# A change to a kernel

A Trainium2 kernel in raw Bass. Each change is traced through the code before it is run; then its result is given, and at the end why.

## The inputs

From the reference program:

~~~python
kernel_name = 'mk_xattn_ffn_d2_seqx_r8_fd5d6e'
~~~

The reference program's inputs, by name, type and shape:

~~~text
x: float32 [64, 64, 128]
ctx_1024: float32 [64, 64, 128]
mask_BxS2_fk1: float32 [64, 64]
mask_BxS2_if1: int32 [64, 64]
L0_xattn_Wq: float32 [128, 1024]
L0_xattn_Wkv: float32 [128, 2048]
L0_xattn_Wo: float32 [1024, 128]
L0_xattn_bo: float32 [128]
L0_ffn_gate_w: float32 [8, 128]
L0_ffn_W1: float32 [8, 192, 128]
L0_ffn_W2: float32 [8, 128, 96]
L0_ffn_Ws1: float32 [384, 128]
L0_ffn_Ws2: float32 [128, 192]
L1_xattn_Wq: float32 [128, 128]
L1_xattn_Wk: float32 [128, 128]
L1_xattn_Wv: float32 [128, 128]
L1_xattn_Wo: float32 [128, 128]
L1_xattn_bo: float32 [128]
L1_ffn_Wg: float32 [8, 128]
L1_ffn_W1: float32 [8, 341, 128]
L1_ffn_W2: float32 [8, 341, 128]
L1_ffn_W3: float32 [8, 128, 341]
~~~

## The kernel

This version passes the check below. Parts that the changes do not touch are left out, as marked.

~~~python
from contextlib import ExitStack
import numpy as np
import concourse.bass as bass
from concourse import mybir
F32 = mybir.dt.float32
F32R = mybir.dt.float32r
I32 = mybir.dt.int32
U32 = mybir.dt.uint32
ALU = mybir.AluOpType
ACT = mybir.ActivationFunctionType
AX_X = mybir.AxisListType.X
P = 128
B, S, D = 64, 64, 128
TOK = B * S
TILES = TOK // P
GROUPS = TILES // 2
GT = 2 * P
GB = GT // S
HEADS = 16
HP = HEADS // 2
# ... lines 21 to 23 left out
E = 8
# ... lines 25 to 33 left out
NT = 2 * TOK // P + E - 1
ROW = D + 2
# ... lines 36 to 39 left out
EPS = 1e-5
NEG = -1e30
MASK_TOL = 1e-8 + 1e-5
class Step:
    def __init__(self, first, reg=None, per=0):
        self.first, self.reg, self.per = first, reg, per
    def times(self, m, add=0):
        c = self.first * m + add
        return c if self.reg is None or not self.per * m else self.reg * (self.per * m) + c
    def plus(self, n):
        return Step(self.first + n, self.reg, self.per)
    def halved(self, add=0):
        c = (self.first + add) // 2
        return c if self.reg is None else self.reg * (self.per // 2) + c
    @property
    def parity(self):
        return self.first % 2
class Turn(Step):
# ... lines 58 to 60 left out
        self.bank = first % banks
    def earlier(self, add=0):
        c = self.first // self.banks + add
        return c if self.reg is None else self.reg * (self.per // self.banks) + c
class Slots:
    def __init__(self, base, sizes, has, first_body, last_body, banks):
        self.sizes, self.has, self.banks, self.before = sizes, has, banks, {}
        for g in range(first_body, last_body + 1):
            self.before[g] = base
            base += sum(n for k, n in sizes if has(g, k))
        self.end = base
        self.per_body = sum(n for _, n in sizes)
        assert 2 * self.per_body % banks == 0
    def turn(self, g, part, n=0):
        k = self.before[g.first] + n
        for name, size in self.sizes:
            if name == part:
                break
            if self.has(g.first, name):
                k += size
        return Turn(k, g.reg, self.per_body * g.per, self.banks)
def has_attn(g, part):
    return {"ln": 0 <= g + 2 < GROUPS, "X": 0 <= g + 1 < GROUPS, "QKa": 0 <= g + 1 < GROUPS,
            "QKb": 0 <= g + 1 < GROUPS, "Va": 0 <= g + 1 < GROUPS, "Vb": 0 <= g + 1 < GROUPS, "S": 0 <= g < GROUPS, "PTodd": 1 <= g <= GROUPS,
            "Wo": 1 <= g <= GROUPS, "tail": 1 <= g <= GROUPS, "PTeven": 0 <= g < GROUPS}[part]
def has_ffn(g, part):
# ... lines 87 to 120 stand in the diff
        v = load(tile, n) if load else None
        return lambda t: v[t.first - tile.first]
# ... lines 123 to 135 left out
def build(nc, x, ctxT, maskT, mask_rows, imask_rows, wa, woa, boa, wfa, wfo,
          wbg, wob, bob, wfb, wfbo, cosT, sinT, hm, vm, cz, rc, rows_d, y_d, out, upto=4):
    phases = range(min(upto, 3))
    with ExitStack() as ctx:
        def sb(name, shape, dt=F32):
            return ctx.enter_context(nc.sbuf_tensor(name, shape, dt))
        def ps(name, shape):
            return ctx.enter_context(nc.psum_tensor(name, shape, F32))
        def sem(name):
            return ctx.enter_context(nc.semaphore(name))
        xs = sb("xs", [P, TILES, D])
        ident = sb("ident", [P, P])
# ... lines 148 to 151 left out
        mhalf = sb("mhalf", [P, 2])
# ... lines 153 to 160 left out
        sml_h = sb("sml_h", [P, 5 * D + 2 * E], F32R)
        sml_l = sb("sml_l", [P, 5 * D + 2 * E], F32R)
# ... lines 163 to 166 left out
        xn = sb("xn", [P, 2, D])
# ... lines 168 to 171 left out
        xh = sb("xh", [P, 2, GT], F32R)
        xl = sb("xl", [P, 2, GT], F32R)
# ... lines 174 to 177 left out
        kT = sb("kT", [P, 2, HP, GT])
# ... lines 179 to 190 left out
        yT = sb("yT", [P, GT])
        lg = sb("lg", [P, 2, E])
        top = sb("top", [P, 2, E])
# ... lines 194 to 199 stand in the diff
        cum = sb("cum", [P, 2, 3, E])
        rankb = sb("rankb", [P, 2, E])
        prod = sb("prod", [P, 2, 2, E])
        slotf = sb("slotf", [P, 2, 2])
        slot = sb("slot", [P, 2, 4], I32)
# ... lines 205 to 219 left out
        oT1 = v[:, 1, 1, GT:2 * GT]
        hbuf = sm[:].rearrange("p a h q -> p (a h q)")[:, 0:4 * CH0].rearrange("p (n c) -> p n c", n=4)
        flat = pT[:].rearrange("p a h q -> p (a h q)")
# ... lines 223 to 232 stand in the diff
        yl = [t[:].rearrange("p a h t -> p (a h t)").rearrange("p (n c) -> p n c", n=TILES) for t in (qT, kT)]
        hT = qT[:, 0].rearrange("p h t -> p (h t)")[:, 0:1024].rearrange("p (n c) -> p n c", n=2)
        (rc_number, rc_first, rc_pad, rc_padnum, rc_edge, rc_upto, rc_tile, rc_unused, rc_before, rc_ones) = (
# ... lines 236 to 255 left out
        s.ln_stats = sem("ln_stats")
        s.var_ready = sem("var_ready")
        s.rstd_ready = sem("rstd_ready")
        s.xn_ready = sem("xn_ready")
# ... lines 260 to 289 left out
        s.dve_waited = sem("dve_waited")
        s.pool_waited = sem("pool_waited")
        s.gate_step = sem("gate_step")
        s.gate_exp_in = sem("gate_exp_in")
        s.gate_exp = sem("gate_exp")
# ... lines 295 to 304 stand in the diff
        s.scattered1 = sem("scattered1")
        s.counted = sem("counted")
# ... lines 307 to 324 left out
        def full(k):
            return ring_full[k.banks][k.bank]
        def free(k):
            return ring_free[k.banks][k.bank]
# ... lines 329 to 332 left out
        scattered = [s.scattered0, s.scattered1]
# ... lines 334 to 340 left out
        if upto < 4:
            wchunks = wchunks[:7]
# ... lines 343 to 353 stand in the diff
            return turn_of(ph, g, "Va", u) if u < 2 else turn_of(ph, g, "Vb", u - 2)
        block = ctx.enter_context(nc.Block())
        @block.sync
        def _(sp):
            def load_w(c):
                if c >= 2:
                    sp.wait_ge(s.w_split, c - 1)
                src, _, _, n = wchunks[c]
                sp.dma_start(wst[:, c % 2, 0:n], src).then_inc(w_landed[c % 2], 16)
            def loads(ph, g):
                if not has_attn(g.first, "ln"):
                    return
                p, a = g.parity, ph // 2 * GROUPS
                if g.first >= 0 or ph:
                    sp.wait_ge(s.cl_ready, g.times(1, a + 1))
                    sp.wait_ge(s.bias_ready, g.times(1, a + 1))
                sp.dma_start(cst[:, p, :], ctxT[:, bass.ds(g.times(GT, 2 * GT), GT)]).then_inc(ctx_in[p], 16)
                rows = mask_rows if ph == 0 else imask_rows
                dst = mrow[:, p, :] if ph == 0 else mrow[:, p, :].bitcast(I32)
                sp.dma_start(dst, rows[0:1, bass.ds(g.times(GT, 2 * GT), GT)].broadcast_to([P, GT])
                             ).then_inc(mrow_in[p], 16)
            xd = x.rearrange("(t p) d -> p t d", p=P)
            sp.dma_start(xs[:, 0:4, :], xd[:, 0:4, :]).then_inc(s.x_first, 16)
# ... lines 377 to 381 left out
            for dst, src in ((bo[0][:], boa), (bo[1][:], bob), (qmask[0:S, :], maskT), (qmask[S:P, :], maskT)):
                sp.dma_start(dst, src).then_inc(s.misc_in, 16)
            loads(0, Step(-1))
            sp.dma_start(xs[:, 4:TILES, :], xd[:, 4:TILES, :]).then_inc(s.x_rest, 16)
            load_w(4)
            load_w(5)
            for dst, src in ((ropec[:], cosT), (ropes[:], sinT), (headmask[:], hm), (causal[:], cz), (vmask[:], vm),
                             (wob_sb[:], wob), (w2a[:], wfo), (w2b[:], wfbo), (rcs[:], rc)):
# ... lines 390 to 404 stand in the diff
            sp.wait_ge(s.pads_stored, E * 16)
            def load_rows(j, base):
                if not has_expert(j.first, "U"):
                    return
                if j.first >= 4:
                    sp.wait_ge(s.e_numbered, j.times(1, -3))
                sp.dma_start(xt[:, j.first % 4, :], rows_d[bass.ds(base(j), P), :]).then_inc(row_in[j.first % 4], 16)
# ... lines 412 to 419 left out
            part = TILES // 4
# ... lines 421 to 431 left out
        def _(pool):
# ... lines 433 to 441 left out
            def rstd_of(ph, g):
                n = ph * GROUPS + 2
                pool.wait_ge(s.ln_stats, g.times(1, n + 1))
                pool.sem_inc(s.pool_waited, 1)
                nc.gpsimd.tensor_scalar(var[:, :], mv[:, :, 1], EPS, None, ALU.add).then_inc(s.var_ready, 1)
                pool.wait_ge(s.var_ready, g.times(1, n + 1))
                nc.gpsimd.tensor_tensor(rstd[:, :], var[:, :], mhalf[:, 0:2], ALU.pow).then_inc(s.rstd_ready, 1)
            def over_keys(t, p):
                return t[:, p, :].unsqueeze(2).broadcast_to([P, HEADS, S])
            def centre(tile, p):
                pool.wait_ge(s.maxed, tile + 1)
                t = sm[:, p].rearrange("p h (b k) -> p (h b) k", b=2)
                nc.gpsimd.tensor_tensor(t, t, over_keys(mx, p), ALU.subtract).then_inc(s.centred, 1)
            def normalise(tile, p):
                pool.wait_ge(s.sum_ready, tile + 1)
                t = sm[:, p].rearrange("p h (b k) -> p (h b) k", b=2)
                nc.gpsimd.tensor_tensor(t, t, over_keys(rinv, p), ALU.mult).then_inc(s.probs, 1)
            def attn_body(ph, g):
                f, n = g.first, ph // 2 * TILES
                if has_attn(f, "PTodd"):
# ... lines 462 to 467 stand in the diff
                    for u, dst in enumerate((qr, kT[:, (f + 1) % 2, 0, :])):
                        k = qk_turn(ph, g, u)
                        pool.wait_ge(free(k), k.earlier(1))
                        nc.gpsimd.tensor_tensor(dst, rope_t[:, 2 * u, :], rope_t[:, 2 * u + 1, :],
                                                ALU.add).then_inc(s.rope_done, 1)
                if has_attn(f, "S"):
# ... lines 474 to 489 stand in the diff
                            scatter(slot[:, b, 2 * t + k:2 * t + k + 1], rows[:, b, t, k, :], scattered[b])
            def expert_body(j, _):
                if has_expert(j.first, "Y"):
                    b = (j.first - 3) % 4
                    pool.wait_ge(s.e_copied, j.times(1, -2))
                    pool.sem_inc(s.pool_waited, 1)
                    nc.gpsimd.indirect_dma_start(y_d, bass.IndirectOffsetOnAxis(ap=idb[:, b:b + 1], axis=0),
# ... lines 497 to 506 stand in the diff
            run_tiles(pool, expert_body)
        @block.scalar
        def _(act):
            def take(k):
                act.wait_ge(full(k), k.earlier(1))
                return ST[:, k.bank, :]
            def copy(o, i):
                return nc.scalar.activation(o, i, ACT.Copy)
            def split_high(c):
                _, h, _, n = wchunks[c]
                act.wait_ge(w_landed[c % 2], 16 * (c // 2 + 1))
                copy(h, wst[:, c % 2, 0:n]).then_inc(s.w_high, 1)
            def x_high(ph, g):
                k = turn_of(ph, g, "X")
                copy(xh[:, (g.first + 1) % 2, :], take(k)[:, 0:GT]).then_inc(s.xh_ready, 1)
# ... lines 522 to 545 left out
            def attn_body(ph, g):
# ... lines 547 to 549 left out
                if has_attn(f, "X"):
                    b = (f + 1) % 2
                    x_high(ph, g)
                    act.wait_ge(ctx_in[b], g.plus(1).halved(a) * 16 + 16)
                    copy(ch[:, b, :], cst[:, b, :]).then_inc(s.ch_ready, 1)
# ... lines 555 to 558 left out
                if has_attn(f, "QKb") and ph == 0:
# ... lines 560 to 565 stand in the diff
                    values(g, 0)
                if has_attn(f, "Wo"):
                    k = turn_of(ph, g, "Wo")
                    nc.scalar.activation(yT[:, :], take(k)[:, 0:GT], ACT.Identity, bias=bo[ph // 2][:, 0:1]
                                         ).then_inc(free(k), 1)
                if has_attn(f, "Vb") and ph == 0:
                    values(g, 1)
# ... lines 573 to 578 stand in the diff
                f, lay = g.first, ph // 2
# ... lines 580 to 585 left out
                for j in range(nj):
# ... lines 587 to 592 left out
                    if has_ffn(f, "Tp" if j == 0 else "T0"):
# ... lines 594 to 596 left out
                            act.wait_ge(s.out_done, before)
# ... lines 598 to 611 stand in the diff
                    copy(xh[:, (f + 1) % 2, 0:P], take(EXPERT.turn(j, "X"))[:, 0:P]).then_inc(s.row_high, 1)
                if has_expert(f, "U"):
# ... lines 614 to 616 left out
                if has_expert(f, "H"):
# ... lines 618 to 620 left out
                    copy(hT[0:BL1, (f - 1) % 2, 0:BN1 * P], take(k)[0:BL1, 0:BN1 * P]).then_inc(free(k), 1)
            def gate_exp(lay, g):
                act.wait_ge(s.gate_exp_in, g.times(1, lay * GROUPS + 2))
                nc.scalar.activation(ex[:], ex[:], ACT.Exp).then_inc(s.gate_exp, 1)
            for c in range(2):
# ... lines 626 to 633 stand in the diff
            V = nc.vector
            def take(k):
                dve.wait_ge(full(k), k.earlier(1))
                return ST[:, k.bank, :]
            def split_low(c):
                _, h, l, n = wchunks[c]
                dve.wait_ge(s.w_high, c + 1)
                V.tensor_tensor(l, wst[:, c % 2, 0:n], h.bitcast(F32), ALU.subtract).then_inc(s.w_split, 1)
            def ln_stats(ph, g):
                f, n = g.first, ph * GROUPS + 2
                if f == -2:
                    if ph == 0:
                        dve.wait_ge(s.x_first, 16)
                    elif ph % 2:
                        last = turn_of(ph - 1, Step(GROUPS), "tail", 2 - (ph + 1) // 2)
                        dve.wait_ge(free(last), last.earlier(1))
                    else:
                        dve.wait_ge(s.x_added, TILES * (ph // 2) + 1)
                if f == 0 and ph == 0:
                    dve.wait_ge(s.x_rest, 16)
                for t in range(2):
                    V.bn_stats(stats[:, t, :], xs[:, bass.ds(g.times(2, 4 + t), 1), :].rearrange("p a d -> p (a d)")
                               ).then_inc(s.bn_done, 1)
                dve.wait_ge(s.bn_done, g.times(2, 2 * n + 2))
                dve.sem_inc(s.dve_waited, 1)
                V.bn_aggr(mv[:, 0, :], stats[:, 0, :])
                V.bn_aggr(mv[:, 1, :], stats[:, 1, :]).then_inc(s.ln_stats, 1)
            def ln_norm(ph, g):
# ... lines 662 to 672 stand in the diff
                k = turn_of(ph, g, "X")
                b = (g.first + 1) % 2
                dve.wait_ge(s.xh_ready, g.times(1, ph * GROUPS + 2))
                V.tensor_tensor(xl[:, b, :], take(k)[:, 0:GT], xh[:, b, :].bitcast(F32), ALU.subtract
                                ).then_inc(free(k), 1)
            def mask_and_max(ph, tile, g, p):
                b = g.parity
                dve.wait_ge(s.scores, tile + 1)
                dve.wait_ge(s.bias_ready, g.times(1, ph // 2 * GROUPS + 1))
                V.scalar_tensor_tensor(out=sm[:, p], in0=SC.rearrange("p a (h k) -> p (a h) k", h=4),
                                       scalar=float((DH0, DH1)[ph // 2]) ** -0.5,
                                       in1=bias[:, b, p * P:(p + 1) * P].unsqueeze(1).broadcast_to([P, HP, P]),
                                       op0=ALU.mult, op1=ALU.add).then_inc(s.masked, 1)
# ... lines 686 to 701 left out
            def masks(ph, g):
# ... lines 703 to 706 left out
                done = [0]
# ... lines 708 to 750 left out
            def attn_body(ph, g):
# ... lines 752 to 755 left out
                if has_attn(f, "X"):
                    x_low(ph, g)
                    dve.wait_ge(s.ch_ready, g.times(1, a + 2))
                    V.tensor_tensor(cl[:, b, :], cst[:, b, :], ch[:, b, :].bitcast(F32), ALU.subtract
# ... lines 760 to 765 stand in the diff
                    if ph == 0:
                        for u in range(4):
                            k = qk_turn(0, g, 2 * u + 1)
                            V.tensor_copy(kT[:, b, 2 * u:2 * u + 2, :], take(k).rearrange("p (h t) -> p h t", h=2)
                                          ).then_inc(free(k), 1)
                    else:
                        if f >= 0:
                            dve.wait_ge(s.rope_done, g.times(2, 2))
                        for u in range(2):
                            k = qk_turn(ph, g, u)
                            i = take(k)
                            for r, tab in enumerate((ropec, ropes)):
                                ins = V.tensor_tensor(
                                    rope_t[:, 2 * u + r, :].rearrange("p (b k) -> p b k", b=GB),
                                    i[:, r * GT:(r + 1) * GT].rearrange("p (b k) -> p b k", b=GB),
                                    tab[:, :].unsqueeze(1).broadcast_to([P, GB, S]), ALU.mult)
                            ins.then_inc(free(k), 1)
# ... lines 783 to 788 stand in the diff
                    sum_inverse(ph, g.times(2, n), g, 0)
                if has_attn(f, "Va"):
                    if ph == 0:
                        values(g, 0)
# ... lines 793 to 798 stand in the diff
                    values(g, 1)
                if has_attn(f, "tail"):
                    for u in range((2, 1)[ph // 2]):
                        k = turn_of(ph, g, "tail", u)
                        n_t = (1, 2)[ph // 2]
                        xg = xs[:, bass.ds(g.times(2, u - 2), n_t), :]
                        V.tensor_tensor(xg, take(k)[:, 0:n_t * D].rearrange("p (t d) -> p t d", t=n_t), xg, ALU.add
# ... lines 806 to 811 stand in the diff
                lay = ph // 2
                n0 = lay * GROUPS + 1
                k = turn_of(ph, g, "L")
                V.tensor_copy(lg[:], take(k)[:, 0:2 * E].rearrange("p (t e) -> p t e", t=2)
                              ).then_inc(free(k), 1)
                dve.wait_ge(free(k), k.earlier(1))
                dve.sem_inc(s.dve_waited, 1)
# ... lines 819 to 843 left out
            def gate_link(g, n0):
                done = [0]
                def step(ins):
                    done[0] += 1
                    ins.then_inc(s.gate_step, 1)
                    dve.wait_ge(s.gate_step, g.times(GATE_STEPS, n0 * GATE_STEPS + done[0]))
                return step
            def ffn_body(ph, g):
# ... lines 852 to 858 left out
                for j in range(nj):
# ... lines 860 to 878 left out
                    if (j == 1 and has_ffn(f, "Tp")) or (j == cn + 1 and has_ffn(f, "T0")):
# ... lines 880 to 882 left out
                        V.tensor_tensor(xt, AO[:, 1 if j == 1 else 0, 0:D], xt, ALU.add).then_inc(s.x_added, 1)
                    if f >= 0 and has_ffn(f, "X") and j == 1:
                        step = gate_top(ph, g)
                    if f >= 0 and has_ffn(f, "X") and j == 2:
                        gate_weights(ph, g, step)
                    if has_ffn(f, "ln") and j == 0:
# ... lines 889 to 914 stand in the diff
                    step(ins)
                    V.tensor_tensor(ex2[:], top[:, :, 0:2], top[:, :, 0:1].broadcast_to([P, 2, 2]), ALU.subtract
                                    ).then_inc(s.route_exp_in, 1)
# ... lines 918 to 921 left out
                    step(V.tensor_tensor(hot[:], iota8[:, :].unsqueeze(1).unsqueeze(1).broadcast_to([P, 2, 2, E]),
                                         topf[:, :, 0:2].unsqueeze(3).broadcast_to([P, 2, 2, E]), ALU.is_equal))
# ... lines 924 to 946 stand in the diff
                def step(ins):
                    done[0] += 1
                    ins.then_inc(s.table_step, 1)
                    dve.wait_ge(s.table_step, done[0])
# ... lines 951 to 978 left out
            def expert_body(j, _):
# ... lines 980 to 995 left out
                if has_expert(f, "U"):
# ... lines 997 to 1002 left out
                    V.scalar_tensor_tensor(out=hbuf[:, f % 4, 0:CH1], in0=GY[:, f % 2, 512:512 + CH1],
                                           scalar=xt[:, f % 4, D:D + 1], in1=ub[:, f % 2, 0:CH1],
                                           op0=ALU.mult, op1=ALU.mult).then_inc(s.e_hidden, 1)
            def add_places():
                part = TILES // 4
                for c in range(4):
                    dve.wait_ge(y_in[c], 32)
                    for k in range(2):
                        xc = xs[:, c * part:(c + 1) * part, :]
                        V.tensor_tensor(xc, xc, yl[k][:, c * part:(c + 1) * part, :], ALU.add).then_inc(s.added, 1)
                        dve.wait_ge(s.added, 2 * c + k + 1)
            dve.sem_inc(s.x_added, 1)
# ... lines 1015 to 1017 left out
            dve.wait_ge(s.misc_in, MISC)
# ... lines 1019 to 1030 stand in the diff
        @block.tensor
        def _(pe):
            T = nc.tensor
            def bank(k):
                if k.reg is not None or k.first >= k.banks:
                    pe.wait_ge(free(k), k.earlier())
                return ST[:, k.bank, :]
            def taken(k):
                pe.wait_ge(free(k), k.earlier(1))
            def waited():
                pe.sem_inc(s.pe_waited, 1)
            def split_product(o, wh, wl, mh, ml):
                T.matmul(o, wh, ml, start=True, stop=False)
                T.matmul(o, wh, mh, start=False, stop=False)
                return T.matmul(o, wl, mh, start=False, stop=True)
            def turn_x(ph, g):
                k = turn_of(ph, g, "X")
# ... lines 1048 to 1055 stand in the diff
                for u in turns:
                    k = qk_turn(ph, g, u)
# ... lines 1058 to 1060 left out
                    if u == 1:
                        pe.wait_ge(s.cl_ready, g.times(1, ph // 2 * GROUPS + 2))
# ... lines 1063 to 1149 left out
            def project_out(ph, g):
# ... lines 1151 to 1162 left out
                ins.then_inc(full(k), 1)
            def turn_back(ph, g):
                taken(turn_of(ph, g, "Wo"))
                for t in range(2):
                    if ph == 0 or t == 0:
                        k = turn_of(ph, g, "tail", t)
                        o = bank(k)
                    a = 0 if ph == 0 else t * P
# ... lines 1171 to 1176 stand in the diff
                    turn_x(ph, g)
                if has_attn(f, "S"):
# ... lines 1179 to 1186 left out
                    project_v(ph, g, (0, 1))
                if has_attn(f, "PTodd"):
# ... lines 1189 to 1194 stand in the diff
                    project_out(ph, g)
                if has_attn(f, "Vb") and ph == 0:
                    project_v(ph, g, (1,))
                if has_attn(f, "PTeven"):
# ... lines 1199 to 1204 stand in the diff
                k = turn_of(ph, g, "L")
                o = bank(k)
                taken(turn_of(ph, g, "X"))
                b, a = (g.first + 1) % 2, 5 * D + ph // 2 * E
                for t in range(2):
                    ins = split_product(o[:, t * E:(t + 1) * E], xh[:, b, t * P:(t + 1) * P], xl[:, b, t * P:(t + 1) * P],
                                        sml_h[:, a:a + E], sml_l[:, a:a + E])
                ins.then_inc(full(k), 1)
            def ffn_body(ph, g):
# ... lines 1214 to 1255 left out
            pe.wait_ge(s.w_split, 4)
            for ph in phases:
# ... lines 1258 to 1278 stand in the diff
                    k = EXPERT.turn(j, "X")
                    o = bank(k)
                    b = (f + 1) % 4
                    pe.wait_ge(row_in[b], Turn(f + 1, j.reg, j.per, 4).earlier(1) * 16)
                    T.transpose(o[:, 0:P], xt[:, b, 0:D], ident[:, :]).then_inc(full(k), 1)
# ... lines 1284 to 1293 left out
                if has_expert(f, "H"):
# ... lines 1295 to 1299 left out
                    ins.then_inc(full(k), 1)
# ... lines 1301 to 1310 left out
            def experts(tile, n):
                _, r = nc.values_load_multi_w_load_instructions(
                    tab_e[0:1, bass.ds(tile.times(1), n)], engines=[mybir.EngineType.PE], min_val=0,
# ... lines 1314 to 1320 stand in the diff
NAMES = ("x ctx_1024 mask_BxS2_fk1 mask_BxS2_if1 L0_xattn_Wq L0_xattn_Wkv L0_xattn_Wo L0_xattn_bo L0_ffn_gate_w "
         "L0_ffn_W1 L0_ffn_W2 L0_ffn_Ws1 L0_ffn_Ws2 L1_xattn_Wq L1_xattn_Wk L1_xattn_Wv L1_xattn_Wo L1_xattn_bo "
# ... lines 1323 to 1366 left out
def kernel(**inputs):
# ... lines 1368 to 1375 left out
    rows_d = nc.dram_tensor("rows_d", (E * REG, ROW), F32, kind="Internal").ap()
    y_d = nc.dram_tensor("y_d", (YROWS, D), F32, kind="Internal").ap()
# ... lines 1378 to 1380 left out
~~~

## The check

Each version is built for the chip and then run in the instruction-level simulator with its race detector on. The run must end, and the outputs must be finite and agree with the reference within bounds. A version can fail by a data race, a semaphore race, a deadlock, NaN or inf, wrong values, a read of memory that it has not written, or a refusal by the build. The simulator fills memory that was never written with NaN and refuses most reads of bytes that still belong to an earlier tile.

## Change 1, to the kernel above

~~~diff
--- before.py
+++ after.py
@@ -87,34 +87,38 @@
     return {"ln": 0 <= g + 2 < GROUPS, "X": 0 <= g + 1 < GROUPS, "Tp": 1 <= g <= GROUPS,
             "T0": 0 <= g < GROUPS, "L": 0 <= g + 1 < GROUPS, "T": 0 <= g < GROUPS}[part]
 def has_route(g, part):
-    return 0 <= g + 2 < GROUPS if part == "ln" else 0 <= g + 1 < GROUPS
+    gates, ranks = 0 <= g - 2 < GROUPS, 0 <= g - 3 < GROUPS
+    return {"gates": gates, "ranks": ranks, "Xr": gates, "LR": gates or ranks}[part]
+def has_attn_route(g, part):
+    return has_route(g, part) if part in ("Xr", "LR") else has_attn(g, part)
 def has_expert(j, part):
     return {"X": 0 <= j + 1 < NT, "U": 0 <= j < NT, "H": 0 <= j - 1 < NT, "O": 0 <= j - 2 < NT,
             "Y": 0 <= j - 3 < NT}[part]
 RING = (4, 2)
+LAST_BODY = (GROUPS, GROUPS, GROUPS + 2)
+LOOP_FIRST, LOOP_PAIRS = (1, 1, 3), (6, 6, 5)
 SLOTS = []
 for _ph in range(3):
     _lay = _ph // 2
     if _ph % 2 == 0:
         _sizes = [("X", 1), ("QKa", (6, 2)[_lay]), ("PTodd", 2), ("QKb", (2, 0)[_lay]), ("Va", (2, 1)[_lay]),
-                  ("Wo", 1), ("Vb", (2, 0)[_lay]), ("PTeven", 2), ("tail", (2, 1)[_lay])]
+                  ("Xr", _lay), ("Wo", 1), ("Vb", (2, 0)[_lay]), ("PTeven", 2), ("tail", (2, 1)[_lay]), ("LR", _lay)]
     else:
         _sizes = [("X", 1), ("Tp", 1), ("T0", 1), ("L", 1), ("T", 2 * CHN0 - 2)]
-    SLOTS.append(Slots(SLOTS[_ph - 2].end if _lay else 0, _sizes, (has_attn, has_ffn)[_ph % 2], -2, GROUPS,
-                       RING[_ph % 2]))
-ROUTE = Slots(SLOTS[1].end, [("X", 1), ("L", 1), ("R", 1)], has_route, -2, GROUPS, RING[1])
-EXPERT = Slots(ROUTE.end, [("X", 1), ("H", 1)], has_expert, -1, NT + 2, RING[1])
-LOOP_FIRST, LOOP_PAIRS = 1, 6
+    SLOTS.append(Slots(SLOTS[_ph - 2].end if _lay else 0, _sizes, (has_attn_route, has_ffn)[_ph % 2], -2,
+                       LAST_BODY[_ph], RING[_ph % 2]))
+EXPERT = Slots(SLOTS[1].end, [("X", 1), ("H", 1)], has_expert, -1, NT + 2, RING[1])
 TILE_FIRST, TILE_UNROLL = 5, 8
 TILE_TURNS = (NT - 1 - TILE_FIRST) // TILE_UNROLL
 TILE_END = TILE_FIRST + TILE_TURNS * TILE_UNROLL
-def run_bodies(eng, first, body):
-    for g in range(first, LOOP_FIRST):
+def run_bodies(eng, first, body, ph):
+    start, pairs = LOOP_FIRST[ph], LOOP_PAIRS[ph]
+    for g in range(first, start):
         body(Step(g))
-    with eng.Fori(0, LOOP_PAIRS) as i:
+    with eng.Fori(0, pairs) as i:
         for p in range(2):
-            body(Step(LOOP_FIRST + p, i, 2))
-    for g in range(LOOP_FIRST + 2 * LOOP_PAIRS, GROUPS + 1):
+            body(Step(start + p, i, 2))
+    for g in range(start + 2 * pairs, LAST_BODY[ph] + 1):
         body(Step(g))
 def run_tiles(eng, body, load=None):
     def values(tile, n):
@@ -194,6 +198,10 @@
         topi = sb("topi", [P, 2, E], U32)
         topf = sb("topf", [P, 2, E])
         rcs = sb("rcs", [P, RC_END])
+        stats_r = sb("stats_r", [P, 2, 6])
+        mv_r = sb("mv_r", [P, 2, 2])
+        var_r = sb("var_r", [P, 2])
+        rstd_r = sb("rstd_r", [P, 2])
         ex2 = sb("ex2", [P, 2, 2])
         hot = sb("hot", [P, 2, 2, E])
         both = sb("both", [P, 2, E])
@@ -223,10 +231,10 @@
         th = flat[:, 0:2 * CH0].rearrange("p (n c) -> p n c", n=2)
         ub = kT[:, 0].rearrange("p h t -> p (h t)")[:, 0:2 * CH0].rearrange("p (n c) -> p n c", n=2)
         vf = v[:].rearrange("p a b c -> p (a b c)")
-        rows = vf[:, 0:8 * ROW].rearrange("p (b t k c) -> p b t k c", b=2, t=2, k=2)
+        rows = kT[:, 0].rearrange("p h t -> p (h t)")[:, GT:GT + 8 * ROW].rearrange("p (b t k c) -> p b t k c", b=2, t=2, k=2)
         xt = vf[:, 8 * ROW:12 * ROW].rearrange("p (n c) -> p n c", n=4)
         yb = vf[:, 12 * ROW:12 * ROW + 4 * D].rearrange("p (n c) -> p n c", n=4)
-        padr = vf[:, 12 * ROW + 4 * D:20 * ROW + 4 * D].rearrange("p (e c) -> p e c", e=E)
+        padr = kT[:, 1].rearrange("p h t -> p (h t)")[:, GT:GT + 8 * ROW].rearrange("p (e c) -> p e c", e=E)
         cmp = flat[:, 2 * CH0:2 * CH0 + NTAB * (E + 7)]
         tj, te, tb, used, alt, tab_e, tab_b = (cmp[:, NTAB * (E + i):NTAB * (E + i + 1)] for i in range(7))
         tab_e, tab_b = tab_e.bitcast(I32), tab_b.bitcast(I32)
@@ -295,10 +303,17 @@
         s.w_ready = sem("w_ready")
         s.stored = sem("stored")
         s.pads_zero = sem("pads_zero")
+        s.r_bn_done = sem("r_bn_done")
+        s.r_stats = sem("r_stats")
+        s.r_var = sem("r_var")
+        s.r_rstd = sem("r_rstd")
+        s.r_xn_ready = sem("r_xn_ready")
+        s.r_xh_ready = sem("r_xh_ready")
         s.choices = sem("choices")
         s.route_exp_in = sem("route_exp_in")
         s.route_exp = sem("route_exp")
         s.route_step = sem("route_step")
+        s.place_step = sem("place_step")
         s.rows_ready = sem("rows_ready")
         s.rows_copied = sem("rows_copied")
         s.scattered0 = sem("scattered0")
@@ -343,11 +358,11 @@
         def chunks_at(ph, g):
             if ph == 0 and g in (-2, 0):
                 return [2, 3] if g else [4, 5, 6]
-            if ph == 2 and g in (14, 15, 16) and upto == 4:
-                return [7 + 2 * (g - 14), 8 + 2 * (g - 14)]
+            if ph == 2 and g in (-2, -1, 0):
+                return [11 + 2 * g, 12 + 2 * g]
             return []
         def turn_of(ph, g, part, n=0):
-            return (SLOTS + [ROUTE])[ph].turn(g, part, n)
+            return SLOTS[ph].turn(g, part, n)
         def qk_turn(ph, g, u):
             return turn_of(ph, g, "QKa", u) if u < 6 else turn_of(ph, g, "QKb", u - 6)
         def v_turn(ph, g, u):
@@ -390,15 +405,17 @@
                 sp.dma_start(dst, src).then_inc(s.later_in, 16)
             loads(0, Step(0))
             load_w(6)
-            run_bodies(sp, 1, lambda g: loads(0, g))
+            run_bodies(sp, 1, lambda g: loads(0, g), 0)
             if upto > 2:
                 if upto == 4:
                     load_w(7)
                     load_w(8)
-                run_bodies(sp, -2, lambda g: loads(2, g))
-                if upto == 4:
-                    for c in range(9, 13):
-                        load_w(c)
+                for g in range(-2, 1):
+                    loads(2, Step(g))
+                    if g >= -1:
+                        load_w(2 * g + 11)
+                        load_w(2 * g + 12)
+                run_bodies(sp, 1, lambda g: loads(2, g), 2)
             sp.wait_ge(s.tables, 1)
             for p in range(2):
                 sp.wait_ge(scattered[p], GROUPS // 2 * 4 * 16)
@@ -462,6 +479,8 @@
                     normalise(g.times(2, n - 1), 1)
                 if has_attn(f, "ln"):
                     rstd_of(ph, g)
+                if ph and has_route(f, "gates"):
+                    rstd_r_of(g)
                 if has_attn(f, "S"):
                     centre(g.times(2, n), 0)
                 if has_attn(f, "X") and ph == 2:
@@ -474,16 +493,22 @@
                     normalise(g.times(2, n), 0)
                 if has_attn(f, "S"):
                     centre(g.times(2, n + 1), 1)
+                if ph:
+                    scatter_rows(g)
             def scatter(index, row, done):
                 nc.gpsimd.indirect_dma_start(rows_d, bass.IndirectOffsetOnAxis(ap=index, axis=0), row, None
                                              ).then_inc(done, 16)
-            def route_body(g):
-                if has_route(g.first, "ln"):
-                    rstd_of(3, g)
-                if has_route(g.first, "X"):
-                    b = (g.first + 1) % 2
-                    pool.wait_ge(s.rows_copied, g.times(1, 2))
-                    pool.wait_ge(s.rows_ready, g.times(1, 2))
+            def rstd_r_of(g):
+                pool.wait_ge(s.r_stats, g.times(1, -1))
+                pool.sem_inc(s.pool_waited, 1)
+                nc.gpsimd.tensor_scalar(var_r[:, :], mv_r[:, :, 1], EPS, None, ALU.add).then_inc(s.r_var, 1)
+                pool.wait_ge(s.r_var, g.times(1, -1))
+                nc.gpsimd.tensor_tensor(rstd_r[:, :], var_r[:, :], mhalf[:, 0:2], ALU.pow).then_inc(s.r_rstd, 1)
+            def scatter_rows(g):
+                if has_route(g.first, "ranks"):
+                    b = (g.first - 3) % 2
+                    pool.wait_ge(s.rows_copied, g.times(1, -2))
+                    pool.wait_ge(s.rows_ready, g.times(1, -2))
                     pool.sem_inc(s.pool_waited, 1)
                     for t in range(2):
                         for k in range(2):
@@ -497,10 +522,9 @@
                                                  yb[:, b, :], None).then_inc(e_stored[b], 16)
             for ph in phases:
                 if ph % 2 == 0:
-                    run_bodies(pool, -2, lambda g: attn_body(ph, g))
+                    run_bodies(pool, -2, lambda g: attn_body(ph, g), ph)
                 else:
-                    run_bodies(pool, -2, lambda g: rstd_of(ph, g) if has_ffn(g.first, "ln") else None)
-            run_bodies(pool, -2, route_body)
+                    run_bodies(pool, -2, lambda g: rstd_of(ph, g) if has_ffn(g.first, "ln") else None, ph)
             pool.wait_ge(s.pads_ready, 1)
             for e in range(E):
                 scatter(padi[:, e:e + 1], padr[:, e, :], s.pads_stored)
@@ -560,6 +584,8 @@
                     queries(g, (3,))
                 if has_attn(f, "PTodd"):
                     out_high(ph, g.times(2, n - 1), 1)
+                if ph and has_route(f, "gates"):
+                    route_high(g)
                 if has_attn(f, "S"):
                     exp(g.times(2, n), 0)
                 if has_attn(f, "Va") and ph == 0:
@@ -573,6 +599,8 @@
                 if has_attn(f, "PTeven"):
                     probs_turned(ph, g, "PTeven", 0)
                     out_high(ph, g.times(2, n), 0)
+                if ph and has_route(f, "gates"):
+                    route_exp(g)
                 for c in chunks_at(ph, f if g.reg is None else None):
                     split_high(c)
             def ffn_body(ph, g):
@@ -598,14 +626,14 @@
                         copy(hT[0:bl, (j + 1) % 2, 0:bn * P], i[0:bl, 0:bn * P]).then_inc(free(turned), 1)
                     if j == 2 and has_ffn(f, "X") and f >= 0:
                         gate_exp(lay, g)
-            def route_body(g):
-                b = (g.first + 1) % 2
-                if has_route(g.first, "X"):
-                    x_high(3, g)
-                    act.wait_ge(s.xn_ready, g.times(1, 3 * GROUPS + 2))
-                    copy(rows[:, b, :, 1, 0:D], rows[:, b, :, 0, 0:D]).then_inc(s.rows_copied, 1)
-                    act.wait_ge(s.route_exp_in, g.times(1, 2))
-                    nc.scalar.activation(ex2[:], ex2[:], ACT.Exp).then_inc(s.route_exp, 1)
+            def route_high(g):
+                b = g.parity
+                copy(xh[:, b, :], take(turn_of(2, g, "Xr"))[:, 0:GT]).then_inc(s.r_xh_ready, 1)
+                act.wait_ge(s.r_xn_ready, g.times(1, -1))
+                copy(rows[:, b, :, 1, 0:D], rows[:, b, :, 0, 0:D]).then_inc(s.rows_copied, 1)
+            def route_exp(g):
+                act.wait_ge(s.route_exp_in, g.times(1, -1))
+                nc.scalar.activation(ex2[:], ex2[:], ACT.Exp).then_inc(s.route_exp, 1)
             def expert_body(j, _):
                 f = j.first
                 if has_expert(f, "X"):
@@ -626,8 +654,7 @@
                 split_high(c)
             act.wait_ge(s.misc_in, MISC)
             for ph in phases:
-                run_bodies(act, -2, lambda g: (attn_body, ffn_body)[ph % 2](ph, g))
-            run_bodies(act, -2, route_body)
+                run_bodies(act, -2, lambda g: (attn_body, ffn_body)[ph % 2](ph, g), ph)
             run_tiles(act, expert_body)
         @block.vector
         def _(dve):
@@ -662,11 +689,8 @@
                 n = ph * GROUPS + 2
                 dve.wait_ge(s.rstd_ready, g.times(1, n + 1))
                 dve.wait_ge(s.ln_stats, g.times(1, n + 1))
-                if ph == 3 and g.first >= 0:
-                    b = g.parity
-                    dve.wait_ge(scattered[b], g.halved() * 64 + 64)
                 for t in range(2):
-                    ins = V.tensor_scalar(rows[:, g.parity, t, 0, 0:D] if ph == 3 else xn[:, t, :], xs[:, bass.ds(g.times(2, 4 + t), 1), :].rearrange("p a d -> p (a d)"),
+                    ins = V.tensor_scalar(xn[:, t, :], xs[:, bass.ds(g.times(2, 4 + t), 1), :].rearrange("p a d -> p (a d)"),
                                           mv[:, t, 0:1], rstd[:, t:t + 1], ALU.subtract, ALU.mult)
                 ins.then_inc(s.xn_ready, 1)
             def x_low(ph, g):
@@ -760,6 +784,8 @@
                                     ).then_inc(s.cl_ready, 1)
                 if has_attn(f, "ln"):
                     ln_stats(ph, g)
+                if ph and has_route(f, "gates"):
+                    route_stats(g)
                 if has_attn(f, "S"):
                     mask_and_max(ph, g.times(2, n), g, 0)
                 if has_attn(f, "X"):
@@ -783,6 +809,8 @@
                     masks(ph, g)
                 if has_attn(f, "ln"):
                     ln_norm(ph, g)
+                if ph and has_route(f, "gates"):
+                    route_norm(g)
                 if has_attn(f, "PTodd"):
                     out_low(ph, g.times(2, n - 1), 1)
                 if has_attn(f, "S"):
@@ -793,6 +821,8 @@
                     else:
                         place_values(g)
                         place_queries(g)
+                if ph and has_route(f, "gates"):
+                    route_low(g)
                 if has_attn(f, "S"):
                     mask_and_max(ph, g.times(2, n + 1), g, 1)
                 if has_attn(f, "Vb") and ph == 0:
@@ -806,6 +836,8 @@
                                         ).then_inc(free(k), 1)
                 if has_attn(f, "PTeven"):
                     out_low(ph, g.times(2, n), 0)
+                if ph and has_route(f, "LR"):
+                    route(g)
                 for c in chunks_at(ph, f if g.reg is None else None):
                     split_low(c)
             def gate_top(ph, g):
@@ -889,26 +921,58 @@
                         ln_stats(ph, g)
                     if has_ffn(f, "ln") and j == 1:
                         ln_norm(ph, g)
-            ROUTE_STEPS = 11
-            def route_link(g):
+            PLACE_STEPS, ROUTE_STEPS = 2, 8
+            def route_link(counter, steps, g, ahead):
                 done = [0]
                 def step(ins):
                     done[0] += 1
-                    ins.then_inc(s.route_step, 1)
-                    dve.wait_ge(s.route_step, g.times(ROUTE_STEPS, ROUTE_STEPS + done[0]))
+                    ins.then_inc(counter, 1)
+                    dve.wait_ge(counter, g.times(steps, ahead * steps + done[0]))
                 return step, done
-            def route_body(g):
+            def route_stats(g):
+                for t in range(2):
+                    V.bn_stats(stats_r[:, t, :], xs[:, bass.ds(g.times(2, t - 4), 1), :].rearrange("p a d -> p (a d)")
+                               ).then_inc(s.r_bn_done, 1)
+                dve.wait_ge(s.r_bn_done, g.times(2, -2))
+                dve.sem_inc(s.dve_waited, 1)
+                V.bn_aggr(mv_r[:, 0, :], stats_r[:, 0, :])
+                V.bn_aggr(mv_r[:, 1, :], stats_r[:, 1, :]).then_inc(s.r_stats, 1)
+            def route_norm(g):
+                b = g.parity
+                dve.wait_ge(s.r_rstd, g.times(1, -1))
+                dve.wait_ge(s.r_stats, g.times(1, -1))
+                if g.first >= 4:
+                    dve.wait_ge(scattered[b], g.halved(-4) * 64)
+                for t in range(2):
+                    ins = V.tensor_scalar(rows[:, b, t, 0, 0:D],
+                                          xs[:, bass.ds(g.times(2, t - 4), 1), :].rearrange("p a d -> p (a d)"),
+                                          mv_r[:, t, 0:1], rstd_r[:, t:t + 1], ALU.subtract, ALU.mult)
+                ins.then_inc(s.r_xn_ready, 1)
+            def route_low(g):
+                k = turn_of(2, g, "Xr")
+                b = g.parity
+                dve.wait_ge(s.r_xh_ready, g.times(1, -1))
+                V.tensor_tensor(xl[:, b, :], take(k)[:, 0:GT], xh[:, b, :].bitcast(F32), ALU.subtract).then_inc(free(k), 1)
+            def route(g):
                 f = g.first
-                b = (f + 1) % 2
-                if has_route(f, "X"):
-                    x_low(3, g)
-                if has_route(f, "ln"):
-                    ln_stats(3, g)
-                if has_route(f, "X"):
-                    step, done = route_link(g)
-                    k = turn_of(3, g, "L")
-                    V.tensor_copy(lg[:], take(k)[:, 0:2 * E].rearrange("p (t e) -> p t e", t=2)).then_inc(free(k), 1)
-                    dve.wait_ge(free(k), k.earlier(1))
+                k = turn_of(2, g, "LR")
+                i = take(k)
+                if has_route(f, "gates"):
+                    ins = V.tensor_copy(lg[:], i[:, 0:2 * E].rearrange("p (t e) -> p t e", t=2))
+                if has_route(f, "ranks"):
+                    ins = V.tensor_tensor(rankb[:], i[:, 2 * E:4 * E].rearrange("p (t e) -> p t e", t=2),
+                                          rc_first.unsqueeze(1).broadcast_to([P, 2, E]), ALU.add)
+                ins.then_inc(free(k), 1)
+                dve.wait_ge(free(k), k.earlier(1))
+                if has_route(f, "ranks"):
+                    step, done = route_link(s.place_step, PLACE_STEPS, g, -3)
+                    step(V.tensor_tensor(prod[:], hot[:], rankb[:].unsqueeze(2).broadcast_to([P, 2, 2, E]), ALU.mult))
+                    step(V.tensor_reduce(slotf[:], prod[:], AX_X, ALU.add))
+                    V.tensor_copy(slot[:, 1 - g.parity, :], slotf[:].rearrange("p t k -> p (t k)")).then_inc(s.rows_ready, 1)
+                    assert done[0] == PLACE_STEPS
+                if has_route(f, "gates"):
+                    b = g.parity
+                    step, done = route_link(s.route_step, ROUTE_STEPS, g, -2)
                     dve.sem_inc(s.dve_waited, 1)
                     for t in range(2):
                         ins = V.max(top[:, t, :], lg[:, t, :])
@@ -924,23 +988,13 @@
                     step(V.tensor_tensor(both[:], hot[:, :, 0, :], hot[:, :, 1, :], ALU.add))
                     step(V.tensor_tensor(cum[:, b, 1, :], cum[:, 1 - b, 2, :], both[:, 0, :], ALU.add))
                     V.tensor_tensor(cum[:, b, 2, :], cum[:, b, 1, :], both[:, 1, :], ALU.add).then_inc(s.choices, 1)
-                    dve.wait_ge(s.route_exp, g.times(1, 2))
+                    V.tensor_copy(rows[:, b, :, :, D + 1],
+                                  rc_number.rearrange("p (t k) -> p t k", k=2)[:, bass.ds(g.times(2, -4), 2), :])
+                    dve.wait_ge(s.route_exp, g.times(1, -1))
                     step(V.tensor_reduce(gs[:, :], ex2[:], AX_X, ALU.add))
                     step(V.reciprocal(gr[:, :], gs[:, :]))
                     V.scalar_tensor_tensor(out=rows[:, b, :, :, D], in0=ex2[:], scalar=0.5,
                                            in1=gr[:, :].unsqueeze(2).broadcast_to([P, 2, 2]), op0=ALU.mult, op1=ALU.mult)
-                    V.tensor_copy(rows[:, b, :, :, D + 1],
-                                  rc_number.rearrange("p (t k) -> p t k", k=2)[:, bass.ds(g.times(2, 2), 2), :])
-                if has_route(f, "ln"):
-                    ln_norm(3, g)
-                if has_route(f, "X"):
-                    k = turn_of(3, g, "R")
-                    step(V.tensor_tensor(rankb[:], take(k)[:, 0:2 * E].rearrange("p (t e) -> p t e", t=2),
-                                         rc_first.unsqueeze(1).broadcast_to([P, 2, E]), ALU.add))
-                    dve.sem_inc(free(k), 1)
-                    step(V.tensor_tensor(prod[:], hot[:], rankb[:].unsqueeze(2).broadcast_to([P, 2, 2, E]), ALU.mult))
-                    step(V.tensor_reduce(slotf[:], prod[:], AX_X, ALU.add))
-                    V.tensor_copy(slot[:, b, :], slotf[:].rearrange("p t k -> p (t k)")).then_inc(s.rows_ready, 1)
                     assert done[0] == ROUTE_STEPS
             def make_tables():
                 done = [0]
@@ -1019,12 +1073,12 @@
             for ph in phases:
                 if ph == 1:
                     dve.wait_ge(s.later_in, LATER)
-                run_bodies(dve, -2, lambda g: (attn_body, ffn_body)[ph % 2](ph, g))
-            V.memset(cum[:], 0.0)
-            V.memset(padr[:], 0.0).then_inc(s.pads_zero, 1)
-            dve.wait_ge(s.pads_zero, 1)
-            V.tensor_copy(padr[:, :, D + 1], rc_padnum).then_inc(s.pads_zero, 1)
-            run_bodies(dve, -2, route_body)
+                if ph == 2:
+                    V.memset(cum[:], 0.0)
+                    V.memset(padr[:], 0.0).then_inc(s.pads_zero, 1)
+                    dve.wait_ge(s.pads_zero, 1)
+                    V.tensor_copy(padr[:, :, D + 1], rc_padnum).then_inc(s.pads_zero, 1)
+                run_bodies(dve, -2, lambda g: (attn_body, ffn_body)[ph % 2](ph, g), ph)
             make_tables()
             run_tiles(dve, expert_body)
             add_places()
@@ -1048,8 +1102,7 @@
                 o = bank(k)
                 pe.wait_ge(s.xn_ready, g.times(1, ph * GROUPS + 2))
                 for t in range(2):
-                    i = xn[:, t, :] if ph < 3 else rows[:, (g.first + 1) % 2, t, 0, 0:D]
-                    ins = T.transpose(o[:, t * P:(t + 1) * P], i, ident[:, :])
+                    ins = T.transpose(o[:, t * P:(t + 1) * P], xn[:, t, :], ident[:, :])
                 ins.then_inc(full(k), 1)
             def project_qk(ph, g, turns):
                 b = (g.first + 1) % 2
@@ -1171,6 +1224,31 @@
                     ins = T.transpose(o[:, a:a + P], yT[:, t * P:(t + 1) * P], ident[:, :])
                     if ph == 0 or t == 1:
                         ins.then_inc(full(k), 1)
+            def turn_rows(g):
+                k = turn_of(2, g, "Xr")
+                o = bank(k)
+                pe.wait_ge(s.r_xn_ready, g.times(1, -1))
+                for t in range(2):
+                    ins = T.transpose(o[:, t * P:(t + 1) * P], rows[:, g.parity, t, 0, 0:D], ident[:, :])
+                ins.then_inc(full(k), 1)
+            def route(g):
+                f, b = g.first, g.parity
+                k = turn_of(2, g, "LR")
+                o = bank(k)
+                if has_route(f, "ranks"):
+                    pe.wait_ge(s.choices, g.times(1, -2))
+                    for t in range(2):
+                        a = (2 + t) * E
+                        T.matmul(o[:, a:a + E], rc_before, both[:, t, :], start=True, stop=False)
+                        ins = T.matmul(o[:, a:a + E], rc_ones, cum[:, 1 - b, 1, :] if t else cum[:, b, 2, :],
+                                       start=False, stop=True)
+                if has_route(f, "gates"):
+                    taken(turn_of(2, g, "Xr"))
+                    a = 5 * D + E
+                    for t in range(2):
+                        ins = split_product(o[:, t * E:(t + 1) * E], xh[:, b, t * P:(t + 1) * P],
+                                            xl[:, b, t * P:(t + 1) * P], sml_h[:, a:a + E], sml_l[:, a:a + E])
+                ins.then_inc(full(k), 1)
             def attn_body(ph, g):
                 f = g.first
                 if has_attn(f, "X"):
@@ -1189,6 +1267,8 @@
                     weight_values(ph, g, "PTodd", g.plus(-1), 1)
                 if has_attn(f, "S"):
                     scores(ph, g, 1)
+                if ph and has_route(f, "gates"):
+                    turn_rows(g)
                 if has_attn(f, "Va") and ph == 0:
                     project_v(ph, g, (0,))
                 if has_attn(f, "Wo"):
@@ -1199,6 +1279,8 @@
                     turn_probs(ph, g, "PTeven", g, 0)
                 if has_attn(f, "tail"):
                     turn_back(ph, g)
+                if ph and has_route(f, "LR"):
+                    route(g)
                 if has_attn(f, "PTeven"):
                     weight_values(ph, g, "PTeven", g, 0)
             def logits(ph, g):
@@ -1258,21 +1340,7 @@
                 if ph == 1:
                     pe.wait_ge(s.w_split, 7)
                     pe.wait_ge(s.later_in, LATER)
-                run_bodies(pe, -2, lambda g: (attn_body, ffn_body)[ph % 2](ph, g))
-            def route_body(g):
-                if not has_route(g.first, "X"):
-                    return
-                b = (g.first + 1) % 2
-                turn_x(3, g)
-                logits(3, g)
-                k = turn_of(3, g, "R")
-                o = bank(k)
-                pe.wait_ge(s.choices, g.times(1, 2))
-                for t in range(2):
-                    T.matmul(o[:, t * E:(t + 1) * E], rc_before, both[:, t, :], start=True, stop=False)
-                    prev = cum[:, b, 1, :] if t else cum[:, 1 - b, 2, :]
-                    ins = T.matmul(o[:, t * E:(t + 1) * E], rc_ones, prev, start=False, stop=True)
-                ins.then_inc(full(k), 1)
+                run_bodies(pe, -2, lambda g: (attn_body, ffn_body)[ph % 2](ph, g), ph)
             def expert_body(j, expert):
                 f = j.first
                 if has_expert(f, "X"):
@@ -1314,7 +1382,7 @@
                     max_val=E - 1, skip_runtime_bounds_check_because="the table holds numbers of experts")
                 return r
             pe.wait_ge(s.w_split, 13)
-            run_bodies(pe, -2, route_body)
+            pe.wait_ge(s.choices, GROUPS)
             T.matmul(AO[:, 0, 0:E], rc_ones, cum[:, (GROUPS - 1) % 2, 2, :], start=True, stop=True).then_inc(s.counted, 1)
             pe.wait_ge(s.tables, 1)
             run_tiles(pe, expert_body, experts)
~~~

### Trace

1. The diff, hunk by hunk.
 - `has_route`, `has_attn_route`: routing parts are now "gates" (g 2..17), "ranks" (g 3..18), `Xr`, `LR`.
 - `LAST_BODY`, `LOOP_FIRST`, `LOOP_PAIRS` are per phase; phase 2 gains ring slots `Xr` and `LR`; `ROUTE` goes.
 - New SBUF tensors `stats_r`, `mv_r`, `var_r`, `rstd_r`.
 - `rows` moves from `v` to `kT[:, 0]`, and `padr` to `kT[:, 1]`, both from element `GT`.
 - New semaphores `r_*` and `place_step`.
 - `chunks_at` moves chunks 7..12 to phase 2 bodies -2, -1, 0; SP loads follow.
 - Pool: `rstd_r_of`, and `scatter_rows` at the end of the attention body.
 - ACT: `route_high`, `route_exp`.
 - DVE: `ln_norm` loses its `scattered` wait; `route_stats`, `route_norm`, `route_low` and `route` are added; the `cum` and `padr` memsets move to the start of phase 2.
 - PE: `turn_rows` and `route` are added; the old `route_body` goes; `pe.wait_ge(s.choices, GROUPS)` stands before the count.

2. Loop and ring. Phase 2 runs -2..2 unrolled, pairs from 3 for 5 trips (3..12), then 13..18. Every part is present throughout 3..12. The body's slots are 1+2+2+0+1+1+1+0+2+1+1 = 12, and 24 is a multiple of 4, so the assertion holds. PE issues `turn_rows` before `project_out`, and `route` after `turn_back`, matching the position of `Xr` before `Wo` and `LR` last.

3. Space of the moved views. `kT[:, 0]` flattens to 8*256 = 2048 elements. `rows` takes 256..1295 (8*130 = 1040), and so does `padr` in the other half. Phase 2's printed key write is `kT[:, (f + 1) % 2, 0, :]`, elements 0..255, so there is no overlap. `ub` shares `kT[:, 0]`, but the expert loads wait for all scatters, and phase 1's use ends before body 2. This closes on printed accesses.

4. Weight chunks. Body -2 gives 7 and 8, body -1 gives 9 and 10, body 0 gives 11 and 12. `load_w(9)` waits for `w_split` 8, reached by the split of chunk 7 in DVE body -2, while chunks 7 and 8 are loaded beforehand. `load_w(11)` waits for 10, reached in body -1. No cycle shows. The chunk destinations are left out, so whether an early split meets a phase 1 reader cannot be told.

5. Counts. First gate body g=2: `r_stats` waits for 2-1 = 1, `r_bn_done` for 2, `r_rstd` for 1, `route_exp` for 1. First rank body g=3: `choices` waits for 1, `rows_copied` and `rows_ready` for 1. `place_step` at g=3 is 2*3-6+done = done. `ROUTE_STEPS` is 11 less the three moved steps, or 8, so g=2 gives done. At g=17 `choices` reaches 16, which meets `GROUPS`.

6. `cum` and `both`. At g=3 the ranked group is 0, with data in `cum[:, 0]`; PE reads `cum[:, b, 2, :]` with b=1 (zeroed) and `cum[:, 1 - b, 1, :]`. That is right. DVE overwrites `both` and `cum[:, b]` only after `take(k)` of `LR`, which PE raised after those reads. `hot` is read by `prod`, whose step waits, before gates rewrite it. The last group is 15 at g=17, parity 1, and the count reads index 1. All agree.

7. `xh` reuse. In body g, attention X writes `xh[:, (g+1)%2]` and routing uses `xh[:, g%2]`. ACT writes after `Xr` is full; the next X at g+1 writes the same half after PE's `turn_x(g+1)`, issued behind `route(g)`. The Trainium skill page on TensorE says matmuls start and complete in program order, so that read is over.

8. Is `rows` free when it is rewritten? In body g `route_norm` (DVE) writes `rows[:, b, t, 0, 0:D]`, b = g.parity, group g-2. The previous owner is group g-4. Its reader is the DMA from `scatter(..., rows[:, b, t, k, :], scattered[b])`, issued at the end of Pool body g-1 with four increments of 16. So `scattered[b]` must have reached ((g-4)//2 + 1)*64.

9. The code waits:
 `if g.first >= 4:` / `dve.wait_ge(scattered[b], g.halved(-4) * 64)`.
 At g=4, `halved(-4)` is (4-4)//2 = 0, so the wait is for 0 and passes at once; 64 is needed for group 0. At g=6 (first=4, i=1) it waits for 64, where 128 is needed. At g=13 it waits for (9//2)*64 = 256, where group 9 needs 320. The removed line had `g.halved() * 64 + 64`, which gave 64 for its first reuse.

10. The odd bodies are worse: in the loop p=0 has `first` 3, so `g.first >= 4` is false in the trace and no wait is emitted for g=5, 7, 9, 11. Group 3 overwrites `rows[:, 1]` of group 1 with no wait on `scattered1` at all.

11. Could another chain order it? `route_norm` at g=4 waits for `r_rstd` 3. Pool raises it in `rstd_r_of(4)`, which Pool issues after `scatter_rows(3)`; but that is the issue of the DMA, not its completion. The Trainium skill's DMA page makes the completion semaphore, at its full increment, the sign that a transfer is done; `r_rstd` is incremented by the Pool arithmetic alone. The other printed wait on `scattered` is SP's final one. `rows_copied` and `rows_ready` run towards Pool, not back. Nothing printed orders the DMA's read of `rows[:, 0]` before the DVE write in body 4.

12. Further effects. `slot[:, 1 - g.parity, :]` is rewritten at g=5 for group 2; the index read of group 0's scatter is covered only by the same deficient wait at g=4, so it too lacks an order. At g=6 the wait for 64 on `scattered0` could be filled by increments from groups 0 and 2 together, since both may be in flight; that is a semaphore doubt, but it lies two bodies later than the unordered write.

13. Weighing. The sure fault, met first, is the write of `rows[:, 0]` in body 4 against group 0's scatter, still unordered; the odd halves follow in body 5. Under a detector of unordered accesses it is reported even if the transfer would finish early. The mixed wait at g=6 ranks second; wrong values would need the DMA to be slow. The forecast is a data race on `rows` between DVE and the indirect DMA.

Verdict before the run: it fails with a data race (chance of passing: 7 in 100).

### Result

The version failed with a data race.

~~~text
RaceCondition: Single-core race (core 0)
WRITE(kT) without proper synchronization with prior op READ(kT) that updates scattered0 to 16, but this WRITE only waited on scattered0 >= 0. The prior op is SDMA packets on SWDGE queue 0 (qPoolDynamic) engines 0,1,2,3,4,5,6,7,8,9,10,11,12,13,14,15 (#0 on engine 0).
Prior Instruction I-656 :  PL DMACopy out=[dt.float32@rows_d_set:[[130, 33792], [1, 130]]] in=[dt.float32@kT_set+256:[[4096, 128], [1, 130]], dt.int32@slot_set:[[8, 128], [1, 1]], R[Pool_last_index_654]] queue=qPoolDynamic mode=Copy oob_is_err=True cce_op=AluOpType.bypass single_packet=False ant_dge_precooked=False  update:S[scattered0]+=16
Current Instruction I-3700 : DVE TensorScalarPtr wait:S[scattered0]>=R[DVE_tmp_3697] out=[dt.float32@kT_set+256:[[4096, 128], [1, 128]]] in=[dt.float32@xs_set:R[DVE_tmp_3553][[4096, 128], [1, 128]], dt.float32@mv_r_set:[[4, 128], [1, 1]], dt.float32@rstd_r_set:[[2, 128], [1, 1]]] op0=AluOpType.subtract reverse0=False op1=AluOpType.mult reverse1=False apply_transpose=False is_tensor_scalar_addr=False is_scalar_tensor_tensor=False is_tensor_tensor_scan=False negate_second_output=False 
~~~

## Trying a fix

Steps 9 and 10 found this fault. The message's `WRITE(kT)` at +256 is `route_norm`; its `scattered0 >= 0` is `halved(-4) * 64`, opposite the DMA's read. A repair needs `halved(-2) * 64` from body 3, so looped odd bodies wait too, which also orders `slot`.

~~~diff
--- before.py
+++ after.py
@@ -942,6 +942,6 @@
                 dve.wait_ge(s.r_rstd, g.times(1, -1))
                 dve.wait_ge(s.r_stats, g.times(1, -1))
-                if g.first >= 4:
-                    dve.wait_ge(scattered[b], g.halved(-4) * 64)
+                if g.first >= 3:
+                    dve.wait_ge(scattered[b], g.halved(-2) * 64)
                 for t in range(2):
                     ins = V.tensor_scalar(rows[:, b, t, 0, 0:D],
~~~

Body 3 waits for 0, bodies 4 and 5 for 64, body 17 for 448: each is the full count through group g-4. Pool issues that scatter in body g-1, and the next one on the same semaphore follows `rows_ready` of body g+1, so neither a deadlock nor a mixed count appears. The slot written in body g was released by the wait in body g-1. Left-out chunk destinations and later bodies remain the risk, and it is moderate. Chance of passing: 83 in 100.

The patched version passed the check.

The run confirms the patch as a whole, in the simulator only, as the patched version was not run on a chip. It cures the fault: body g waits for all transfers through group g-4, and for none of the next. Body 3's added wait is for 0 and holds nothing back. No part of the change is given up. The looped odd bodies' wait was not tested alone; the printed lines show no further place to mend.

## Why change 1 failed

The deciding rule is in the Trainium skill's DMA page: the full completion increment shows that a transfer has finished, and its issue does not. Before the change, `g.halved() * 64 + 64` in `ln_norm`, under `g.first >= 0`, covered each reuse in both parities.

A chip is exposed too: nothing orders the transfer's read before the overwrite, so scattered rows may carry another group's data. How often is not run.

The trace in hindsight. The forecast of a data race was right, and steps 8 to 11 decided it. The recounts agree: 12 slots, 1040 elements, 64 against 128 at body 6, 256 against 320 at body 13.

Step 10's missing odd waits and step 12's mixed increments and `slot` reuse were not reported, since the run stopped at the first race. The patched version has none of them: body 5 waits for 64 on `scattered1`, body 6 for 128 on `scattered0`, and body 4's wait for 64 precedes the rewrite of `slot[:, 0]` in body 5. Step 4 left the chunk destinations open, as those lines are left out; the passing run reported nothing there.

To carry over. When a pipelined stage moves to later bodies, recompute each buffer-reuse wait for the first reuse of both parities, and check that a Python guard on `first` still holds for every body that the loop stands for.
